# A change to a kernel

A Trainium2 kernel in raw Bass. Each change is traced through the code before it is run; then its result is given, and at the end why.

## The inputs

From the reference program:

~~~python
kernel_name = 'mk_xattn_ffn_d2_seqx_r8_a82b44'
~~~

The reference program's inputs, by name, type and shape:

~~~text
x: float32 [4, 256, 128]
ctx_1024: float32 [4, 512, 128]
mask_BxS2_bf1: bool [4, 512]
mask_1xSxS2_ff0: float32 [1, 256, 512]
L0_xattn_ln_x_g: float32 [128]
L0_xattn_ln_x_b: float32 [128]
L0_xattn_ln_l_g: float32 [128]
L0_xattn_ln_l_b: float32 [128]
L0_xattn_qn_g: float32 [64]
L0_xattn_kn_g: float32 [64]
L0_xattn_Wq: float32 [128, 1024]
L0_xattn_Wkv: float32 [128, 2048]
L0_xattn_Wout: float32 [1024, 128]
L0_xattn_bout: float32 [128]
L0_ffn_group_centroids: float32 [8, 128]
L0_ffn_expert_centroids: float32 [32, 128]
L0_ffn_bias: float32 [32]
L0_ffn_wg: float32 [32, 128, 256]
L0_ffn_wu: float32 [32, 128, 256]
L0_ffn_wd: float32 [32, 256, 128]
L0_ffn_sg: float32 [128, 256]
L0_ffn_su: float32 [128, 256]
L0_ffn_sd: float32 [256, 128]
L1_xattn_kernel_q: float32 [1, 1, 128, 128]
L1_xattn_kernel_k: float32 [1, 1, 128, 128]
L1_xattn_kernel_v: float32 [1, 1, 128, 128]
L1_xattn_bias_q: float32 [128]
L1_xattn_bias_k: float32 [128]
L1_xattn_bias_v: float32 [128]
L1_ffn_Wr: float32 [128, 32]
L1_ffn_br: float32 [32]
L1_ffn_Wg_s: float32 [128, 64]
L1_ffn_bg_s: float32 [64]
L1_ffn_Wu_s: float32 [128, 64]
L1_ffn_bu_s: float32 [64]
L1_ffn_Wd_s: float32 [64, 128]
L1_ffn_bd_s: float32 [128]
L1_ffn_Wg: float32 [32, 128, 64]
L1_ffn_bg: float32 [32, 64]
L1_ffn_Wu: float32 [32, 128, 64]
L1_ffn_bu: float32 [32, 64]
L1_ffn_Wd: float32 [32, 64, 128]
L1_ffn_bd: float32 [32, 128]
~~~

## The kernel

This version passes the check below. Parts that the changes do not touch are left out, as marked.

~~~python
from contextlib import ExitStack
import concourse.bass as bass
from concourse import mybir
def build(nc, A, out):
    f32, bf16, u8, u32 = mybir.dt.float32, mybir.dt.bfloat16, mybir.dt.uint8, mybir.dt.uint32
    ALU = mybir.AluOpType
    ACT = mybir.ActivationFunctionType
    AX = mybir.AxisListType
    P = 128
    NB, S, D = A["x"].shape
    SC = A["ctx_1024"].shape[1]
    XT = NB * S // P
    CT = NB * SC // P
    CTB = SC // P
    QT = S // P
    KT = CTB + QT
    NKEY = KT * P
    DH = A["L0_xattn_qn_g"].shape[0]
    INNER = A["L0_xattn_Wq"].shape[1]
    HP = INNER // P
    NP = NB * HP
    HA = DH + 2
    NE, _, HID = A["L0_ffn_wg"].shape
    NG = A["L0_ffn_group_centroids"].shape[0]
    EG = NE // NG
    K0 = 4
    CAP = int(NB * S / NE * K0 * 1.25)
    HCAP = CAP // 2
    HT = HID // P
    RING = 8
    E2, _, I2 = A["L1_ffn_Wg"].shape
    K1 = 8
    PR = E2 // 2
    NHALF = NB * S // 512
    BIG_NEG = -1.0e30
    ctx = ExitStack()
    with ctx:
        def sb(name, shape, dt=f32):
            return ctx.enter_context(nc.sbuf_tensor(name, shape, dt))
        def sem(name):
            return ctx.enter_context(nc.semaphore(name))
        slots_in = nc.dram_tensor("slots_in", (NE * CAP, D), f32, kind="Internal").ap()
        slots_out = nc.dram_tensor("slots_out", (NE * CAP, D), f32, kind="Internal").ap()
# ... lines 44 to 57 left out
        q_scale = sb("q_scale", [HA, 1])
# ... lines 59 to 97 left out
        kT = [sb(f"kT{p}", [HA, 2, NKEY]) for p in range(2)]
        qT = [sb(f"qT{p}", [HA, 2, S]) for p in range(2)]
        kTb = sb("kTb", [HA, 2, NKEY], bf16)
        qTb = sb("qTb", [HA, 2, S], bf16)
# ... lines 102 to 161 left out
        PS = ctx.enter_context(nc.psum_tensor("PS", [P, 8, 512], f32))
# ... lines 163 to 176 left out
        n_row_dmas = 12
        cur_done = [sem(f"cur_done{p}") for p in range(2)]
        ss_done, kn_done, cast_done = (sem(n) for n in "ss_done kn_done cast_done".split())
        w_filled, w_act, w_dve = sem("w_filled"), sem("w_act"), sem("w_dve")
        m_filled, m_read = sem("m_filled"), sem("m_read")
        st_done, exp_done, pv_done, pool_added, dve_added, sum_done, o_done, rc_done = (
            sem(n) for n in "st_done exp_done pv_done pool_added dve_added sum_done o_done rc_done".split())
# ... lines 184 to 206 left out
        SETUP = ([("vec", "dve")] + [("ctx_raw", "act")] * 4 + [("kp", "act")] * 4
                 + [("vp", "dve")] * 4 + [("cent", "dve")]
                 + [("lat", "dve")] * 2 + [("ctx_n", "dve")] * 4 + [("ff0", "act")] * 2)
        def setup_emptied(f):
            who = SETUP[f - 8][1]
            return who, sum(1 for s in SETUP[:f - 7] if s[1] == who)
        def setup_own(kind, k):
            return [i for i, s in enumerate(SETUP) if s[0] == kind][k]
        def work_fills(s):
            if s > NP - 2:
                return []
            k = s < NP - 2
            return ["V0", "T0", "T1"] + ["K0"] * k + ["V1", "T2", "T3"] + ["K1"] * k + ["R0"]
        PRO = ["K0", "K1", "V0", "V1", "T0", "T1", "T2", "T3", "R0", "K2", "K3"]
        E_BANK, M_BANK, O_BANK = 0, 2, 7
        W_BANK = {name: 4 + k % 3 for k, name in enumerate(work_fills(1))} | {"K2": 4, "K3": 5}
        def by_dve(seq):
            return sum(1 for f in seq if f[0] == "T")
        def by_act(seq):
            return len(seq) - by_dve(seq)
        def until_left(seq, name):
            while seq and W_BANK[seq[-1]] != W_BANK[name]:
                seq = seq[:-1]
            return seq
        def work(n, s, name):
            seq = work_fills(s)
            k = seq.index(name)
            steady = work_fills(1)
            def base(count, m):
                return count(PRO) + count(steady) * m
            before = PRO if s == 0 else work_fills(s - 1)
            at = until_left((before + seq)[:len(before) + k], name)
            who = "dve" if at[-1][0] == "T" else "act"
            count = by_dve if who == "dve" else by_act
            free = (who, base(count, n) - count(before) + count(at))
            return (base(len, n) + k + 1, W_BANK[name], base(by_act, n) + by_act(seq[:k + 1]),
                    base(by_dve, n) + by_dve(seq[:k + 1]), free)
        def work_pro(name):
            k = PRO.index(name)
            at = until_left(PRO[:k], name)
            free = None if not at else ("dve", by_dve(at)) if at[-1][0] == "T" else ("act", by_act(at))
            return k + 1, W_BANK[name], by_act(PRO[:k + 1]), by_dve(PRO[:k + 1]), free
        def pairs(eng, pair):
            pair(0, 0)
            pair(1, 1)
            with eng.Fori(1, NP // 2 - 1) as q:
                pair(2 * q, 2)
                pair(2 * q + 1, 3)
            pair(NP - 2, NP - 2)
            pair(NP - 1, NP - 1)
        block = ctx.enter_context(nc.Block())
        @block.sync
        def _(sp):
# ... lines 260 to 289 left out
            def load_weights(e, r):
                sp.dma_start(w_g[r][:, :], A["L0_ffn_wg"][bass.ds(e, 1)].rearrange("a d h -> (a d) h")) \
                    .then_inc(w_slot[r], 16)
                sp.dma_start(w_u[r][:, :], A["L0_ffn_wu"][bass.ds(e, 1)].rearrange("a d h -> (a d) h")) \
                    .then_inc(w_slot[r], 16)
                sp.dma_start(w_d[r][:, :, :],
                             A["L0_ffn_wd"][bass.ds(e, 1)].rearrange("a (c p) d -> p (a c) d", p=P)) \
                    .then_inc(w_slot[r], 16)
            def load_slots(e, r):
                sp.dma_start(xe[r][:, :, :],
                             slots_in[bass.ds(e * CAP, CAP), :].rearrange("(c p) d -> p c d", p=HCAP)) \
                    .then_inc(x_slot[r], 16)
            def store_y(e, k):
                sp.wait_ge(y_evac, e + 1)
                sp.dma_start(slots_out[bass.ds(e * CAP, CAP), :].rearrange("(c p) d -> p c d", p=HCAP),
                             ye[k % 4][:, :, :]).then_inc(y_stored[k % 4], 16)
            for r in range(RING):
                load_weights(r, r)
            def copy_cur(m, p):
                sp.dma_start(act_cur[p][:, :], actT[:, bass.ds(m // HP, 1), :].rearrange("d a k -> d (a k)")) \
                    .then_inc(cur_done[p], 16)
            sp.wait_ge(s0_dve, sum(1 for s in SETUP if s[1] == "dve"))
            copy_cur(0, 0)
            copy_cur(1, 1)
            sp.wait_ge(w_filled, work_pro("V1")[0])
            copy_cur(2, 0)
            def copy_after(n, s):
                sp.wait_ge(w_filled, work(n, s, "V1")[0])
                copy_cur(n + 3, (s + 1) % 2)
            copy_after(0, 0)
# ... lines 320 to 336 left out
            def load_pair(j, r):
                dst = f_w[r]
                sp.dma_start(dst[:, 0, :, :], A["L1_ffn_Wg"][bass.ds(2 * j, 2)].rearrange("e d i -> d e i")) \
                    .then_inc(f_slot[r], 16)
                sp.dma_start(dst[:, 1, :, :], A["L1_ffn_Wu"][bass.ds(2 * j, 2)].rearrange("e d i -> d e i")) \
                    .then_inc(f_slot[r], 16)
                sp.dma_start(f_wd[r], A["L1_ffn_Wd"][bass.ds(2 * j, 2)].rearrange("e i d -> (e i) d")) \
                    .then_inc(f_slot[r], 16)
# ... lines 345 to 357 left out
        def _(pool):
            g = nc.gpsimd
            pool_n = [0]
            def link(ins):
                pool_n[0] += 1
                ins.then_inc(pool_step, 1)
                pool.wait_ge(pool_step, pool_n[0])
# ... lines 365 to 394 left out
            pool.wait_ge(ld_cent, 32)
            g.tensor_tensor(cent_sq[:, :], cent[:, :], cent[:, :], ALU.mult).then_inc(cent_ss, 1)
            pool.wait_ge(cent_ss, 2)
            link(g.tensor_scalar(cent_n[:, :], cent_n[:, :], 1e-24, None, ALU.max))
            link(g.tensor_tensor(cent_n[:, :], cent_n[:, :], neg_half[0:NG + NE, 0:1], ALU.pow))
            g.tensor_scalar(cent[:, :], cent[:, :], cent_n[:, 0:1], None, ALU.mult).then_inc(cent_ready, 1)
            link(g.memset(pair_sel[:, :, :], 0.0))
            for s in range(3):
# ... lines 403 to 411 left out
            def stand_alone():
                pool.sem_inc(pool_passed, 1)
            def norm_half(m, j, t3_count):
# ... lines 415 to 423 left out
                if j == 0 and t3_count is not None:
                    pool.wait_ge(w_filled, t3_count)
                    stand_alone()
                g.tensor_tensor(
                    kn_aug[:, tiles, :, 0:DH],
                    kq_raw[:, tiles, :].rearrange("p t (h d) -> p t h d", h=2),
                    rk[:, cols].rearrange("p (t h) -> p t h", h=2).unsqueeze(3).broadcast_to([P, 4, 2, DH]),
                    ALU.mult).then_inc(kn_done, 1)
                if j == 0:
                    g.tensor_copy(
# ... lines 434 to 436 left out
            def add(n, s, c):
                pool.wait_ge(exp_done, 6 * n + c + 1)
                if c == 1:
                    if s > 1:
                        pool.wait_ge(sum_done, n - 1)
                    first = pT[0]
                else:
                    pool.wait_ge(pool_added, 3 * n + c - 1)
                    first = p_sum[s % 2]
                stand_alone()
                g.tensor_tensor(p_sum[s % 2][:, :, :], first[:, :, :], pT[c % 3][:, :, :], ALU.add) \
                    .then_inc(pool_added, 1)
# ... lines 449 to 453 left out
            def pair(n, s):
                add(n, s, 1)
                add(n, s, 2)
                if s < NP - 2:
                    norm_half(n + 2, 0, work(n, s, "T3")[0])
                add(n, s, 3)
                if s < NP - 2:
                    norm_half(n + 2, 1, None)
            pairs(pool, pair)
            def ln_pow(k):
                pool.wait_ge(ln_stats, XT * (k + 1))
                link(g.tensor_scalar(ve[:, 0:XT], mv[:, 0:XT, 1], 1e-5, None, ALU.add))
                g.tensor_tensor(rstd[:, 0:XT], ve[:, 0:XT], neg_half[:, 0:XT], ALU.pow).then_inc(ln_rstd, 1)
            ln_pow(0)
            pool.wait_ge(ln_norm, XT)
            g.tensor_tensor(hsq[:, :, :], h_tok[:, :, :], h_tok[:, :, :], ALU.mult).then_inc(hsq_done, 1)
            pool.wait_ge(hsq_done, 2)
            link(g.tensor_scalar(rn[:, :], rn[:, :], 1e-24, None, ALU.max))
# ... lines 472 to 497 left out
        def _(pe):
            t = nc.tensor
            def emptied(free):
                if free is not None:
                    pe.wait_ge(w_act if free[0] == "act" else w_dve, free[1])
            def setup_bank(f):
                if f >= 8:
                    who, n = setup_emptied(f)
                    pe.wait_ge(s0_act if who == "act" else s0_dve, n)
                return f % 8
            pe.wait_ge(consts_ready, 2)
            for f, (kind, _) in enumerate(SETUP):
# ... lines 510 to 545 left out
                last.then_inc(s0_filled, 1)
            pe.wait_ge(s0_act, sum(1 for s in SETUP if s[1] == "act"))
            pe.wait_ge(s0_dve, sum(1 for s in SETUP if s[1] == "dve"))
            def project(m, s, name, info):
                _, bank, _, _, free = info
                emptied(free)
                half = int(name[1]) % 2
                if name[0] == "K" and half == 0:
                    pe.wait_ge(cur_done[s % 2], (m - s % 2) * 8 + 16)
                cols = bass.ds(m % HP * P, P)
                for i in range(2 if name == "V1" else 4):
                    tile_i = 4 * half + i
                    a = 1 if name[0] == "V" else 2 if tile_i >= KT else 0
                    if tile_i >= KT:
                        tile_i -= QT
                    last = t.matmul(PS[:, bank, i * P:(i + 1) * P], act_cur[s % 2][:, tile_i * P:(tile_i + 1) * P],
                                    w_qkv[:, a, cols], start=True, stop=True)
                last.then_inc(w_filled, 1)
            def turn(m, name, info):
                _, bank, _, _, free = info
                emptied(free)
                j = int(name[1])
                if j < 2:
                    pe.wait_ge(kn_done, 3 * m + 2 + j)
                for i in range(4):
                    last = t.transpose(PS[0:HA, bank, i * P:(i + 1) * P],
                                       kn_aug[:, 4 * (j % 2) + i, j // 2, :], ident[:, :])
                last.then_inc(w_filled, 1)
            def maxima(n, s, i):
                h, qt = i // QT, i % QT
                pe.wait_ge(cast_done, 4 * n + 2 * h + 2)
                if not (s == 0 and i == 0):
                    pe.wait_ge(m_read, 4 * n + i)
                for c in range(2):
                    last = t.matmul(PS[:, M_BANK + c, 0:NKEY // 2], qTb[:, h, qt * P:(qt + 1) * P],
                                    kTb[:, h, c * (NKEY // 2):(c + 1) * (NKEY // 2)], start=True, stop=True)
                last.then_inc(m_filled, 1)
            def shift_rows(n, info):
                _, bank, _, _, free = info
                emptied(free)
                pe.wait_ge(m_read, 4 * n + 4)
                for i in range(2 * QT):
                    last = t.matmul(PS[DH:DH + 1, bank, i * P:(i + 1) * P], negm[:, i:i + 1], ident_b[:, :],
                                    start=True, stop=True)
                last.then_inc(w_filled, 1)
            def scores(n, s, c):
                if c == 0:
                    pe.wait_ge(w_act, work_pro("R0")[2] if s == 0 else work(n - 1, s - 1, "R0")[2])
                if not (s == 0 and c < 2):
                    pe.wait_ge(exp_done, 6 * n + c - 1)
                for h in range(2):
                    last = t.matmul(PS[:, E_BANK + c % 2, h * S:(h + 1) * S], kT[s % 2][:, h, c * P:(c + 1) * P],
                                    qT[s % 2][:, h, :], start=True, stop=True)
                last.then_inc(st_done, 1)
            def weigh(n, s, c):
                pe.wait_ge(exp_done, 6 * n + c + 1)
                if c == 0 and s > 0:
                    pe.wait_ge(o_done, n)
                for h in range(2):
                    last = t.matmul(PS[h * DH:(h + 1) * DH, O_BANK, 0:S], v_cur[s % 2][:, c, h, :],
                                    pT[c % 3][:, h, :], start=(c == 0), stop=(c == KT - 1),
                                    skip_group_check=True)
                last.then_inc(pv_done, 1)
            def sums(n, s):
                pe.wait_ge(dve_added, 2 * n + 2)
                for h in range(2):
                    last = t.matmul(PS[h * DH:(h + 1) * DH, O_BANK, S:2 * S], ones_f[:, :],
                                    p_sum[s % 2][:, h, :], start=True, stop=True, skip_group_check=True)
                last.then_inc(sum_done, 1)
# ... lines 615 to 625 left out
            def pair(n, s):
                def w(name):
                    return work(n, s, name)
                last, kq = s > NP - 2, s < NP - 2
                def turns(*names):
                    if not last:
                        for name in names:
                            turn(n + 1, name, w(name))
                def step(name):
                    if name[0] == "V" and not last:
                        project(n + 1, s + 1, name, w(name))
                    if name[0] == "K" and kq:
                        project(n + 2, s + 2, name, w(name))
                def maxima_next(i):
                    if not last:
                        maxima(n + 1, s + 1, i)
                if s > 0:
                    weigh(n - 1, s - 1, 5)
                scores(n, s, 0)
                if s > 0:
                    sums(n - 1, s - 1)
                step("V0")
                scores(n, s, 1)
                turns("T0", "T1")
                scores(n, s, 2)
                weigh(n, s, 0)
                step("K0")
                step("V1")
                maxima_next(0)
                turns("T2", "T3")
                step("K1")
                scores(n, s, 3)
                weigh(n, s, 1)
                maxima_next(1)
                scores(n, s, 4)
                weigh(n, s, 2)
                maxima_next(2)
                weigh(n, s, 3)
                maxima_next(3)
                scores(n, s, 5)
                weigh(n, s, 4)
                if not last:
                    shift_rows(n + 1, w("R0"))
# ... lines 669 to 679 left out
            def turn_h(k):
                for i in range(XT):
                    if i % 4 == 0:
                        pe.wait_ge(ln_norm, XT * k + i + 4)
                    last = t.transpose(PS[:, i // 4, (i % 4) * P:(i % 4 + 1) * P], h_tok[:, i, :], ident[:, :])
                    if i % 4 == 3:
                        last.then_inc(ln_T, 1)
# ... lines 687 to 692 left out
            def shared_up(v):
                j, half = v // 2, v % 2
                if v >= 2:
                    pe.wait_ge(sh_mul, v - 1)
                for a in range(2):
                    last = t.matmul(PS[:, 2 + 2 * a + v % 2, :], w_sh0[:, a, j * P:(j + 1) * P],
                                    hT[:, half * 512:(half + 1) * 512], start=True, stop=True)
                last.then_inc(sh_filled, 1)
# ... lines 701 to 766 left out
            def scores1(i):
                b, c = i // 2, i % 2
                if i >= 2:
                    pe.wait_ge(s2_relu, i - 1)
                for kt in range(2):
                    col = b * SC + (2 * c + kt) * P
                    last = t.matmul(PS[:, 4 + i % 2, kt * S:(kt + 1) * S], kpT[:, col:col + P],
                                    qpT[:, b * S:(b + 1) * S], start=True, stop=True)
                last.then_inc(s2_filled, 1)
            def weigh1(b):
                pe.wait_ge(s2_masked, 2 * b + 2)
                if b >= 2:
                    pe.wait_ge(o2_read, b - 1)
                for qt in range(QT):
                    for kt in range(CTB):
                        last = t.matmul(PS[:, 6 + b % 2, qt * D:(qt + 1) * D], lg[b % 2][:, kt, qt * P:(qt + 1) * P],
                                        vp[:, b * CTB + kt, :], start=(kt == 0), stop=(kt == CTB - 1))
                last.then_inc(o2_filled, 1)
# ... lines 785 to 796 left out
            last.then_inc(r1_filled, 1)
            def up1(v, v0, w_gate, w_up, rows, spread=None):
                half = v0 % 2
                if not (isinstance(v, int) and v < 2):
                    pe.wait_ge(f_h, v - 1)
                cols = hT[:, half * 512:(half + 1) * 512]
                t.matmul(PS[0:rows, 0 + half, :], w_gate, cols, start=True, stop=True)
                last = t.matmul(PS[0:rows, 2 + half, :], w_up, cols, start=True, stop=True)
                if spread is not None:
                    last = t.matmul(PS[:, 4 + half, :], spread, splitT[:, half * 512:(half + 1) * 512],
                                    start=True, stop=True)
                last.then_inc(f_filled, 1)
            def down1(v, half, w, rows, first=False):
                pe.wait_ge(f_h, v + 1)
                for q in range(4):
                    last = t.matmul(PS[:, 6 + half, q * D:(q + 1) * D], f_hT[half][0:rows, q * P:(q + 1) * P], w,
                                    start=(first and q == 0), stop=True, skip_group_check=True)
                last.then_inc(f_acc, 1)
# ... lines 815 to 834 left out
            def unit(j, r, half, down):
                v = 2 * j + 2 + half
                if half == 0:
                    pe.wait_ge(f_slot[r], (j - r) * 12 + 48)
                up1(v, half, f_w[r][:, 0, :, :].rearrange("d e i -> d (e i)"),
                    f_w[r][:, 1, :, :].rearrange("d e i -> d (e i)"), P,
                    spread=pair_sel[:, bass.ds(j, 1), :].rearrange("p a c -> p (a c)"))
                if down:
                    rd = r if half else (r - 1) % 4
                    down1(v - 1, 1 - half, f_wd[rd], P)
# ... lines 845 to 856 left out
        def _(act):
# ... lines 858 to 864 left out
            def row(i, name, lo, n):
                act.dma_start(vec_rows[i:i + 1, lo:lo + n], A[name].rearrange("(a n) -> a n", a=1)) \
                    .then_inc(ld_rows, 16)
# ... lines 868 to 879 left out
            for f, (kind, who) in enumerate(SETUP):
# ... lines 881 to 885 left out
                if kind == "ctx_raw":
                    s_.activation(ctxT[:, 512 * k:512 * (k + 1)], src, ACT.Copy).then_inc(s0_act, 1)
                elif kind == "kp":
                    act.wait_ge(vec_ready, 1)
# ... lines 890 to 892 left out
                    s_.activation(ff0T[:, :, k * P:(k + 1) * P], src.rearrange("p (c q) -> p c q", c=CTB), ACT.Copy) \
                        .then_inc(s0_act, 1)
            def keep_v(s, name, info):
                count, bank, _, _, _ = info
                act.wait_ge(w_filled, count)
                lo, hi = (0, 4) if name == "V0" else (4, KT)
                s_.activation(v_cur[s % 2][:, lo:hi, :, :],
                              PS[:, bank, 0:(hi - lo) * P].rearrange("p (t h d) -> p t h d", t=hi - lo, h=2),
                              ACT.Copy).then_inc(w_act, 1)
            def keep_kq(m, s, j, info):
                count, bank, _, _, _ = info
                act.wait_ge(w_filled, count)
                if j == 0 and s > 0:
                    act.wait_ge(kn_done, 3 * m)
                src = PS[:, bank, :].rearrange("p (t n) -> p t n", t=4)
                s_.activation(kq_sq[:, 4 * j:4 * j + 4, :], src, ACT.Square)
                s_.activation(kq_raw[:, 4 * j:4 * j + 4, :], src, ACT.Copy).then_inc(w_act, 1)
            def cast(s, name, info):
                act.wait_ge(w_dve, info[3])
                h = int(name[1]) // 2
                if int(name[1]) % 2 == 0:
                    s_.activation(kTb[:, h, 0:4 * P], kT[s % 2][:, h, 0:4 * P], ACT.Copy).then_inc(cast_done, 1)
                else:
                    s_.activation(kTb[:, h, 4 * P:6 * P], kT[s % 2][:, h, 4 * P:6 * P], ACT.Copy)
                    s_.activation(qTb[:, h, :], qT[s % 2][:, h, :], ACT.Copy).then_inc(cast_done, 1)
            def keep_rows(s, info):
                count, bank, _, _, _ = info
                act.wait_ge(w_filled, count)
                s_.activation(qT[s % 2][DH:DH + 1, :, :], PS[DH:DH + 1, bank, :].rearrange("p (h q) -> p h q", h=2),
                              ACT.Copy).then_inc(w_act, 1)
            def exps(n, s, c):
                act.wait_ge(st_done, 6 * n + c + 1)
                if not (s == 0 and c < 3):
                    act.wait_ge(pv_done, 6 * n + c - 2)
                    if c in (1, 2):
                        act.wait_ge(dve_added, 2 * n + c - 2)
                    else:
                        act.wait_ge(pool_added, 3 * n + (0, 0, 0, 1, 1, 2)[c])
                s_.activation(pT[c % 3][:, :, :], PS[:, E_BANK + c % 2, :].rearrange("p (h q) -> p h q", h=2),
                              ACT.Exp).then_inc(exp_done, 1)
            for j in range(2):
                keep_kq(0, 0, j, work_pro(f"K{j}"))
            for name in ("V0", "V1"):
                keep_v(0, name, work_pro(name))
            for name in ("T0", "T1", "T2", "T3"):
                cast(0, name, work_pro(name))
            keep_rows(0, work_pro("R0"))
            for j in range(2):
                keep_kq(1, 1, j, work_pro(f"K{2 + j}"))
            def pair(n, s):
                def w(name):
                    return work(n, s, name)
                v, k = s < NP - 1, s < NP - 2
                exps(n, s, 0)
                if v:
                    keep_v(s + 1, "V0", w("V0"))
                exps(n, s, 1)
                if v:
                    cast(s + 1, "T0", w("T0"))
                    cast(s + 1, "T1", w("T1"))
                exps(n, s, 2)
                if k:
                    keep_kq(n + 2, s + 2, 0, w("K0"))
                if v:
                    keep_v(s + 1, "V1", w("V1"))
                if k:
                    keep_kq(n + 2, s + 2, 1, w("K1"))
                if v:
                    cast(s + 1, "T2", w("T2"))
                exps(n, s, 3)
                if v:
                    cast(s + 1, "T3", w("T3"))
                exps(n, s, 4)
                exps(n, s, 5)
                if v:
                    keep_rows(s + 1, w("R0"))
            pairs(act, pair)
            def keep_hT(k):
                for i in range(2):
                    act.wait_ge(ln_T, 2 * k + i + 1)
                    s_.activation(hT[:, 512 * i:512 * (i + 1)], PS[:, i, :], ACT.Copy).then_inc(ln_evac, 1)
            keep_hT(0)
            def shared_silu(v):
                act.wait_ge(sh_filled, v + 1)
                if v >= 2:
                    act.wait_ge(sh_mul, v - 1)
                s_.activation(sg_t[v % 2][:, :], PS[:, 2 + v % 2, :], ACT.Silu).then_inc(sh_silu, 1)
            shared_silu(0)
            shared_silu(1)
            act.wait_ge(top_ready, 1)
            s_.activation(gate[:, :, :], gate[:, :, :], ACT.Exp).then_inc(gexp_done, 1)
            shared_silu(2)
            shared_silu(3)
            def expert(e, k, up, turn_in=True):
                if turn_in:
                    act.wait_ge(t_filled, e + 1)
                    if not (isinstance(e, int) and e < 2):
                        act.wait_ge(gu_filled, e - 1)
                    s_.activation(xeT[k % 2][:, :], PS[:, k % 2, 0:CAP], ACT.Copy).then_inc(xeT_done, 1)
                if up:
                    r = (k - 1) % RING
# ... lines 994 to 1010 left out
            for i in range(2 * NB):
# ... lines 1012 to 1015 left out
                s_.activation(lg[b % 2][:, 2 * c:2 * c + 2, :], PS[:, 4 + i % 2, :].rearrange("p (k q) -> p k q", k=2),
                              ACT.Relu, scale=float(D) ** -0.5).then_inc(s2_relu, 1)
            keep_hT(2)
            act.wait_ge(logits_ready, 1)
            s_.activation(aff2[:, :, :], aff[:, :, :], ACT.Exp, scale=-1.0).then_inc(e1_exp, 1)
            def silu1(v, half, rows, bias):
                act.wait_ge(f_filled, v + 1)
                if not (isinstance(v, int) and v < 2):
                    act.wait_ge(f_h, v - 1)
                act.sem_inc(act_passed, 1)
                s_.activation(f_sg[half][0:rows, :], PS[0:rows, half, :], ACT.Silu, bias=bias).then_inc(f_silu, 1)
            for half in range(2):
                silu1(half, half, I2, vec[0:I2, 8:9])
            for i in range(2):
                act.wait_ge(wT_filled, i + 1)
                s_.activation(wT[:, 512 * i:512 * (i + 1)], PS[0:E2 + 1, 4 + i, :], ACT.Copy).then_inc(wT_ready, 1)
            act.wait_ge(wT_filled, 3)
            s_.activation(splitT[:, :], PS[:, 7, :].bitcast(bf16)[0:96, 0:XT * P], ACT.Copy).then_inc(wT_ready, 1)
            with act.Fori(0, PR) as j:
                for half in range(2):
                    silu1(2 * j + 2 + half, half, P, vec[:, bass.ds(10 + j, 1)])
        @block.vector
        def _(dve):
            v_ = nc.vector
            dve_n = [0]
            def link(ins):
                dve_n[0] += 1
                ins.then_inc(dve_step, 1)
                dve.wait_ge(dve_step, dve_n[0])
            def normalize(dst, src, t):
                return v_.tensor_scalar(dst, src, mv[:, t, 0:1], rstd[:, t:t + 1], ALU.subtract, ALU.mult)
# ... lines 1047 to 1079 left out
            for f, (kind, who) in enumerate(SETUP):
# ... lines 1081 to 1085 left out
                if kind == "vec":
# ... lines 1087 to 1090 left out
                    v_.scalar_tensor_tensor(q_scale[0:DH, :], vec[0:DH, 6:7], float(DH) ** -0.5, vec[0:DH, 7:8],
                                            ALU.mult, ALU.mult).then_inc(s0_dve, 1)
                elif kind == "vp":
                    dve.wait_ge(ld_bc, 64)
# ... lines 1095 to 1099 left out
                elif kind == "lat":
                    v_.tensor_scalar(actT[:, 2 * k:2 * k + 2, SC:NKEY], src.rearrange("p (b s) -> p b s", b=2),
                                     vec[:, 2:3], vec[:, 3:4], ALU.mult, ALU.add).then_inc(s0_dve, 1)
                elif kind == "ctx_n":
                    v_.tensor_scalar(actT[:, k, 0:SC], src, vec[:, 0:1], vec[:, 1:2], ALU.mult, ALU.add) \
                        .then_inc(s0_dve, 1)
            dve.wait_ge(s0_dve, sum(1 for f in SETUP if f[1] == "dve"))
            v_.tensor_scalar(vp[:, :, :], vp[:, :, :], 0.0, None, ALU.max).then_inc(vp_ready, 1)
            def sum_squares(j, w_act_count):
                dve.wait_ge(w_act, w_act_count)
                v_.tensor_reduce(ss[:, 8 * j:8 * j + 8],
                                 kq_sq[:, 4 * j:4 * j + 4, :].rearrange("p t (h d) -> p (t h) d", h=2), AX.X, ALU.add) \
                    .then_inc(ss_done, 1)
            def keep_turned(s, name, info):
                count, bank, _, _, _ = info
                dve.wait_ge(w_filled, count)
                h = int(name[1]) // 2
                if int(name[1]) % 2 == 0:
                    v_.tensor_copy(kT[s % 2][:, h, 0:4 * P], PS[0:HA, bank, :]).then_inc(w_dve, 1)
                else:
                    v_.tensor_copy(kT[s % 2][:, h, 4 * P:6 * P], PS[0:HA, bank, 0:2 * P])
                    v_.tensor_scalar(qT[s % 2][:, h, :], PS[0:HA, bank, 2 * P:4 * P], q_scale[:, 0:1], None,
                                     ALU.mult).then_inc(w_dve, 1)
            def row_maxima(n, i):
                dve.wait_ge(m_filled, 4 * n + i + 1)
                v_.tensor_reduce(negm[:, i:i + 1], PS[:, M_BANK:M_BANK + 2, 0:NKEY // 2], AX.XY, ALU.max,
                                 negate=True).then_inc(m_read, 1)
            def divide(n):
                dve.wait_ge(sum_done, n + 1)
                v_.reciprocal(rcT[:, :], PS[:, O_BANK, S:2 * S]).then_inc(rc_done, 1)
                dve.wait_ge(rc_done, n + 1)
                v_.tensor_tensor(oT[:, bass.ds(n, 1), :].rearrange("p a s -> p (a s)"), PS[:, O_BANK, 0:S],
                                 rcT[:, :], ALU.mult).then_inc(o_done, 1)
            def add(n, s, c):
                dve.wait_ge(exp_done, 6 * n + c + 1)
                if c == 4:
                    dve.wait_ge(pool_added, 3 * n + 3)
                else:
                    dve.wait_ge(dve_added, 2 * n + 1)
                v_.tensor_tensor(p_sum[s % 2][:, :, :], p_sum[s % 2][:, :, :], pT[c % 3][:, :, :], ALU.add) \
                    .then_inc(dve_added, 1)
            for j in range(2):
                sum_squares(j, work_pro(f"K{j}")[2])
            for name in ("T0", "T1", "T2", "T3"):
                keep_turned(0, name, work_pro(name))
            for i in range(4):
                row_maxima(0, i)
            for j in range(2):
                sum_squares(j, work_pro(f"K{2 + j}")[2])
            def pair(n, s):
                v, k = s < NP - 1, s < NP - 2
                if s > 0:
                    add(n - 1, s - 1, 5)
                    divide(n - 1)
                if v:
                    keep_turned(s + 1, "T0", work(n, s, "T0"))
                    keep_turned(s + 1, "T1", work(n, s, "T1"))
                    row_maxima(n + 1, 0)
                    keep_turned(s + 1, "T2", work(n, s, "T2"))
                    keep_turned(s + 1, "T3", work(n, s, "T3"))
                if k:
                    sum_squares(0, work(n, s, "K0")[2])
                if v:
                    row_maxima(n + 1, 1)
                if k:
                    sum_squares(1, work(n, s, "K1")[2])
                if v:
                    row_maxima(n + 1, 2)
                    row_maxima(n + 1, 3)
                add(n, s, 4)
            pairs(dve, pair)
            add(NP - 1, NP - 1, 5)
# ... lines 1172 to 1177 left out
            def layernorm(k):
                for i in range(XT):
                    last = v_.bn_stats(st[:, i, :], x_tok[:, i, :])
                link(last)
                for i in range(XT):
                    v_.bn_aggr(mv[:, i, :], st[:, i, :]).then_inc(ln_stats, 1)
                dve.wait_ge(ln_rstd, k + 1)
                for i in range(XT):
                    normalize(h_tok[:, i, :], x_tok[:, i, :], i).then_inc(ln_norm, 1)
# ... lines 1187 to 1242 left out
            link(v_.scalar_tensor_tensor(posk[:, :, :], keep[:, :, :], -1e6, slot_f[:, :, :], ALU.mult, ALU.add))
            v_.tensor_scalar(dest_in[:, :, :], posk[:, :, :], 1e6, None, ALU.add).then_inc(dest_ready, 1)
            link(v_.tensor_tensor(gate[:, :, :], gate[:, :, :], keep[:, :, :], ALU.mult))
            for v in range(4):
                j, half = v // 2, v % 2
                dve.wait_ge(sh_silu, v + 1)
                v_.tensor_tensor(hsT[:, j, half * 512:(half + 1) * 512], sg_t[v % 2][:, :], PS[:, 4 + v % 2, :],
                                 ALU.mult).then_inc(sh_mul, 1)
            for i in range(2):
                dve.wait_ge(sh_down, i + 1)
# ... lines 1253 to 1310 left out
            v_.tensor_tensor(w_tok[:, :, 0:E2], aff[:, :, :], tsum[:, :].unsqueeze(2).broadcast_to([P, XT, E2]),
                             ALU.mult).then_inc(w_tok_ready, 1)
            dve.wait_ge(w_tok_ready, 1)
            link(v_.tensor_copy(split[:, :, 0, :], w_tok[:, :, 0:E2]))
# ... lines 1315 to 1337 left out
            for i in range(XT):
                dve.wait_ge(f_acc, 2 * PR + 2 if i >= 4 else 2 * PR + 1)
                v_.tensor_tensor(h_tok[:, i, :], x_tok[:, i, :], PS[:, 6 + i // 4, (i % 4) * D:(i % 4 + 1) * D],
                                 ALU.add).then_inc(out_ready, 1)
def kernel(**inputs):
# ... lines 1343 to 1347 left out
    for name, value in inputs.items():
        a = np.ascontiguousarray(value)
        arrays[f"in_{name}"] = a
        aps[name] = nc.dram_tensor(f"in_{name}", a.shape, mybir.dt.from_np(a.dtype), kind="ExternalInput").ap()
    out = nc.dram_tensor("out_x", arrays["in_x"].shape, mybir.dt.float32, kind="ExternalOutput").ap()
# ... lines 1353 to 1356 left out
~~~

## The check

Each version is built for the chip and then run in the instruction-level simulator with its race detector on. The run must end, and the outputs must be finite and agree with the reference within bounds. A version can fail by a data race, a semaphore race, a deadlock, NaN or inf, wrong values, a read of memory that it has not written, or a refusal by the build. The simulator fills memory that was never written with NaN and refuses most reads of bytes that still belong to an earlier tile.

## Change 1, to the kernel above

~~~diff
--- before.py
+++ after.py
@@ -177,7 +177,7 @@
         n_row_dmas = 12
         cur_done = [sem(f"cur_done{p}") for p in range(2)]
         ss_done, kn_done, cast_done = (sem(n) for n in "ss_done kn_done cast_done".split())
-        w_filled, w_act, w_dve = sem("w_filled"), sem("w_act"), sem("w_dve")
+        w_filled, w_act = sem("w_filled"), sem("w_act")
         m_filled, m_read = sem("m_filled"), sem("m_read")
         st_done, exp_done, pv_done, pool_added, dve_added, sum_done, o_done, rc_done = (
             sem(n) for n in "st_done exp_done pv_done pool_added dve_added sum_done o_done rc_done".split())
@@ -216,36 +216,23 @@
             if s > NP - 2:
                 return []
             k = s < NP - 2
-            return ["V0", "T0", "T1"] + ["K0"] * k + ["V1", "T2", "T3"] + ["K1"] * k + ["R0"]
+            return ["T0", "T1", "V0", "T2", "T3", "V1"] + ["K0", "K1"] * k + ["R0"]
         PRO = ["K0", "K1", "V0", "V1", "T0", "T1", "T2", "T3", "R0", "K2", "K3"]
         E_BANK, M_BANK, O_BANK = 0, 2, 7
         W_BANK = {name: 4 + k % 3 for k, name in enumerate(work_fills(1))} | {"K2": 4, "K3": 5}
-        def by_dve(seq):
-            return sum(1 for f in seq if f[0] == "T")
-        def by_act(seq):
-            return len(seq) - by_dve(seq)
         def until_left(seq, name):
             while seq and W_BANK[seq[-1]] != W_BANK[name]:
                 seq = seq[:-1]
             return seq
         def work(n, s, name):
-            seq = work_fills(s)
-            k = seq.index(name)
-            steady = work_fills(1)
-            def base(count, m):
-                return count(PRO) + count(steady) * m
-            before = PRO if s == 0 else work_fills(s - 1)
-            at = until_left((before + seq)[:len(before) + k], name)
-            who = "dve" if at[-1][0] == "T" else "act"
-            count = by_dve if who == "dve" else by_act
-            free = (who, base(count, n) - count(before) + count(at))
-            return (base(len, n) + k + 1, W_BANK[name], base(by_act, n) + by_act(seq[:k + 1]),
-                    base(by_dve, n) + by_dve(seq[:k + 1]), free)
+            steady, before = len(work_fills(1)), PRO if s == 0 else work_fills(s - 1)
+            k = work_fills(s).index(name)
+            at = until_left(before + work_fills(s)[:k], name)
+            base = len(PRO) + steady * n
+            return base + k + 1, W_BANK[name], base - len(before) + len(at)
         def work_pro(name):
             k = PRO.index(name)
-            at = until_left(PRO[:k], name)
-            free = None if not at else ("dve", by_dve(at)) if at[-1][0] == "T" else ("act", by_act(at))
-            return k + 1, W_BANK[name], by_act(PRO[:k + 1]), by_dve(PRO[:k + 1]), free
+            return k + 1, W_BANK[name], len(until_left(PRO[:k], name)) or None
         def pairs(eng, pair):
             pair(0, 0)
             pair(1, 1)
@@ -499,7 +486,7 @@
             t = nc.tensor
             def emptied(free):
                 if free is not None:
-                    pe.wait_ge(w_act if free[0] == "act" else w_dve, free[1])
+                    pe.wait_ge(w_act, free)
             def setup_bank(f):
                 if f >= 8:
                     who, n = setup_emptied(f)
@@ -547,7 +534,7 @@
             pe.wait_ge(s0_act, sum(1 for s in SETUP if s[1] == "act"))
             pe.wait_ge(s0_dve, sum(1 for s in SETUP if s[1] == "dve"))
             def project(m, s, name, info):
-                _, bank, _, _, free = info
+                _, bank, free = info
                 emptied(free)
                 half = int(name[1]) % 2
                 if name[0] == "K" and half == 0:
@@ -562,7 +549,7 @@
                                     w_qkv[:, a, cols], start=True, stop=True)
                 last.then_inc(w_filled, 1)
             def turn(m, name, info):
-                _, bank, _, _, free = info
+                _, bank, free = info
                 emptied(free)
                 j = int(name[1])
                 if j < 2:
@@ -581,7 +568,7 @@
                                     kTb[:, h, c * (NKEY // 2):(c + 1) * (NKEY // 2)], start=True, stop=True)
                 last.then_inc(m_filled, 1)
             def shift_rows(n, info):
-                _, bank, _, _, free = info
+                _, bank, free = info
                 emptied(free)
                 pe.wait_ge(m_read, 4 * n + 4)
                 for i in range(2 * QT):
@@ -590,7 +577,7 @@
                 last.then_inc(w_filled, 1)
             def scores(n, s, c):
                 if c == 0:
-                    pe.wait_ge(w_act, work_pro("R0")[2] if s == 0 else work(n - 1, s - 1, "R0")[2])
+                    pe.wait_ge(w_act, work_pro("R0")[0] if s == 0 else work(n - 1, s - 1, "R0")[0])
                 if not (s == 0 and c < 2):
                     pe.wait_ge(exp_done, 6 * n + c - 1)
                 for h in range(2):
@@ -644,22 +631,22 @@
                 scores(n, s, 0)
                 if s > 0:
                     sums(n - 1, s - 1)
+                turns("T0", "T1")
                 step("V0")
                 scores(n, s, 1)
-                turns("T0", "T1")
+                turns("T2", "T3")
                 scores(n, s, 2)
                 weigh(n, s, 0)
+                maxima_next(0)
+                step("V1")
+                weigh(n, s, 1)
                 step("K0")
-                step("V1")
-                maxima_next(0)
-                turns("T2", "T3")
+                maxima_next(1)
+                scores(n, s, 3)
                 step("K1")
-                scores(n, s, 3)
-                weigh(n, s, 1)
-                maxima_next(1)
-                scores(n, s, 4)
                 weigh(n, s, 2)
                 maxima_next(2)
+                scores(n, s, 4)
                 weigh(n, s, 3)
                 maxima_next(3)
                 scores(n, s, 5)
@@ -893,31 +880,37 @@
                     s_.activation(ff0T[:, :, k * P:(k + 1) * P], src.rearrange("p (c q) -> p c q", c=CTB), ACT.Copy) \
                         .then_inc(s0_act, 1)
             def keep_v(s, name, info):
-                count, bank, _, _, _ = info
+                count, bank, _ = info
                 act.wait_ge(w_filled, count)
                 lo, hi = (0, 4) if name == "V0" else (4, KT)
                 s_.activation(v_cur[s % 2][:, lo:hi, :, :],
                               PS[:, bank, 0:(hi - lo) * P].rearrange("p (t h d) -> p t h d", t=hi - lo, h=2),
                               ACT.Copy).then_inc(w_act, 1)
             def keep_kq(m, s, j, info):
-                count, bank, _, _, _ = info
+                count, bank, _ = info
                 act.wait_ge(w_filled, count)
                 if j == 0 and s > 0:
                     act.wait_ge(kn_done, 3 * m)
                 src = PS[:, bank, :].rearrange("p (t n) -> p t n", t=4)
                 s_.activation(kq_sq[:, 4 * j:4 * j + 4, :], src, ACT.Square)
                 s_.activation(kq_raw[:, 4 * j:4 * j + 4, :], src, ACT.Copy).then_inc(w_act, 1)
-            def cast(s, name, info):
-                act.wait_ge(w_dve, info[3])
+            def keep_turned(s, name, info):
+                count, bank, _ = info
+                act.wait_ge(w_filled, count)
                 h = int(name[1]) // 2
                 if int(name[1]) % 2 == 0:
-                    s_.activation(kTb[:, h, 0:4 * P], kT[s % 2][:, h, 0:4 * P], ACT.Copy).then_inc(cast_done, 1)
+                    s_.activation(kTb[:, h, 0:4 * P], PS[0:HA, bank, :], ACT.Copy).then_inc(cast_done, 1)
+                    s_.activation(kT[s % 2][:, h, 0:4 * P], PS[0:HA, bank, :], ACT.Copy).then_inc(w_act, 1)
                 else:
-                    s_.activation(kTb[:, h, 4 * P:6 * P], kT[s % 2][:, h, 4 * P:6 * P], ACT.Copy)
-                    s_.activation(qTb[:, h, :], qT[s % 2][:, h, :], ACT.Copy).then_inc(cast_done, 1)
+                    src_k, src_q = PS[0:HA, bank, 0:2 * P], PS[0:HA, bank, 2 * P:4 * P]
+                    s_.activation(kTb[:, h, 4 * P:6 * P], src_k, ACT.Copy)
+                    s_.activation(qTb[:, h, :], src_q, ACT.Copy, scale=q_scale[:, 0:1]).then_inc(cast_done, 1)
+                    s_.activation(kT[s % 2][:, h, 4 * P:6 * P], src_k, ACT.Copy)
+                    s_.activation(qT[s % 2][:, h, :], src_q, ACT.Copy, scale=q_scale[:, 0:1]).then_inc(w_act, 1)
             def keep_rows(s, info):
-                count, bank, _, _, _ = info
+                count, bank, _ = info
                 act.wait_ge(w_filled, count)
+                act.wait_ge(w_act, count - 1)
                 s_.activation(qT[s % 2][DH:DH + 1, :, :], PS[DH:DH + 1, bank, :].rearrange("p (h q) -> p h q", h=2),
                               ACT.Copy).then_inc(w_act, 1)
             def exps(n, s, c):
@@ -935,7 +928,7 @@
             for name in ("V0", "V1"):
                 keep_v(0, name, work_pro(name))
             for name in ("T0", "T1", "T2", "T3"):
-                cast(0, name, work_pro(name))
+                keep_turned(0, name, work_pro(name))
             keep_rows(0, work_pro("R0"))
             for j in range(2):
                 keep_kq(1, 1, j, work_pro(f"K{2 + j}"))
@@ -945,23 +938,21 @@
                 v, k = s < NP - 1, s < NP - 2
                 exps(n, s, 0)
                 if v:
-                    keep_v(s + 1, "V0", w("V0"))
+                    keep_turned(s + 1, "T0", w("T0"))
+                    keep_turned(s + 1, "T1", w("T1"))
                 exps(n, s, 1)
                 if v:
-                    cast(s + 1, "T0", w("T0"))
-                    cast(s + 1, "T1", w("T1"))
+                    keep_v(s + 1, "V0", w("V0"))
+                    keep_turned(s + 1, "T2", w("T2"))
+                    keep_turned(s + 1, "T3", w("T3"))
                 exps(n, s, 2)
-                if k:
-                    keep_kq(n + 2, s + 2, 0, w("K0"))
                 if v:
                     keep_v(s + 1, "V1", w("V1"))
                 if k:
+                    keep_kq(n + 2, s + 2, 0, w("K0"))
+                exps(n, s, 3)
+                if k:
                     keep_kq(n + 2, s + 2, 1, w("K1"))
-                if v:
-                    cast(s + 1, "T2", w("T2"))
-                exps(n, s, 3)
-                if v:
-                    cast(s + 1, "T3", w("T3"))
                 exps(n, s, 4)
                 exps(n, s, 5)
                 if v:
@@ -1110,16 +1101,6 @@
                 v_.tensor_reduce(ss[:, 8 * j:8 * j + 8],
                                  kq_sq[:, 4 * j:4 * j + 4, :].rearrange("p t (h d) -> p (t h) d", h=2), AX.X, ALU.add) \
                     .then_inc(ss_done, 1)
-            def keep_turned(s, name, info):
-                count, bank, _, _, _ = info
-                dve.wait_ge(w_filled, count)
-                h = int(name[1]) // 2
-                if int(name[1]) % 2 == 0:
-                    v_.tensor_copy(kT[s % 2][:, h, 0:4 * P], PS[0:HA, bank, :]).then_inc(w_dve, 1)
-                else:
-                    v_.tensor_copy(kT[s % 2][:, h, 4 * P:6 * P], PS[0:HA, bank, 0:2 * P])
-                    v_.tensor_scalar(qT[s % 2][:, h, :], PS[0:HA, bank, 2 * P:4 * P], q_scale[:, 0:1], None,
-                                     ALU.mult).then_inc(w_dve, 1)
             def row_maxima(n, i):
                 dve.wait_ge(m_filled, 4 * n + i + 1)
                 v_.tensor_reduce(negm[:, i:i + 1], PS[:, M_BANK:M_BANK + 2, 0:NKEY // 2], AX.XY, ALU.max,
@@ -1139,33 +1120,25 @@
                 v_.tensor_tensor(p_sum[s % 2][:, :, :], p_sum[s % 2][:, :, :], pT[c % 3][:, :, :], ALU.add) \
                     .then_inc(dve_added, 1)
             for j in range(2):
-                sum_squares(j, work_pro(f"K{j}")[2])
-            for name in ("T0", "T1", "T2", "T3"):
-                keep_turned(0, name, work_pro(name))
+                sum_squares(j, work_pro(f"K{j}")[0])
             for i in range(4):
                 row_maxima(0, i)
             for j in range(2):
-                sum_squares(j, work_pro(f"K{2 + j}")[2])
+                sum_squares(j, work_pro(f"K{2 + j}")[0])
             def pair(n, s):
                 v, k = s < NP - 1, s < NP - 2
                 if s > 0:
                     add(n - 1, s - 1, 5)
                     divide(n - 1)
                 if v:
-                    keep_turned(s + 1, "T0", work(n, s, "T0"))
-                    keep_turned(s + 1, "T1", work(n, s, "T1"))
-                    row_maxima(n + 1, 0)
-                    keep_turned(s + 1, "T2", work(n, s, "T2"))
-                    keep_turned(s + 1, "T3", work(n, s, "T3"))
+                    for i in range(3):
+                        row_maxima(n + 1, i)
                 if k:
-                    sum_squares(0, work(n, s, "K0")[2])
+                    sum_squares(0, work(n, s, "K0")[0])
                 if v:
-                    row_maxima(n + 1, 1)
+                    row_maxima(n + 1, 3)
                 if k:
-                    sum_squares(1, work(n, s, "K1")[2])
-                if v:
-                    row_maxima(n + 1, 2)
-                    row_maxima(n + 1, 3)
+                    sum_squares(1, work(n, s, "K1")[0])
                 add(n, s, 4)
             pairs(dve, pair)
             add(NP - 1, NP - 1, 5)
~~~

### Trace

1. Hunks, in order.
- `w_dve` goes; `w_act` is to count every fill of banks 4 to 6.
- `work_fills` becomes T0 T1 V0 T2 T3 V1 K0 K1 R0. `work` and `work_pro` return (count, bank, free). `emptied` waits on `w_act`.
- `project`, `turn` and `shift_rows` unpack three values; `scores` waits on `w_act` at R0's fill count.
- The PE `pair` is reordered.
- ACT: `cast` becomes `keep_turned`, reading PSUM and writing kTb, kT, qTb, qT. `keep_rows` gains `act.wait_ge(w_act, count - 1)`. The ACT `pair` is reordered.
- DVE loses `keep_turned`; `sum_squares` waits on index 0; row maxima and sums are reordered.

2. Does fill order equal evacuation order? One semaphore now stands for position, so this must hold. PE pair: `turns("T0","T1")`, V0, `turns("T2","T3")`, V1, K0, K1, R0. ACT pair: T0 T1, V0 T2 T3, V1 K0, K1, R0. Both equal `work_fills`. The ACT prologue is K0 K1 V0 V1 T0..T3 R0 K2 K3, equal to PRO. The PE prologue calls are left out and untouched. Each ACT evacuation increments `w_act` once, on its last instruction. The Trainium skill's TensorE page calls the ACT queue strict FIFO, so value k means fill k has been read.

3. Bank counts. Steady: T0 4, T1 5, V0 6, T2 4, T3 5, V1 6, K0 4, K1 5, R0 6; K2 4, K3 5. Prologue frees: K0, K1, V0 None; V1 3; T0 1; T1 2; T2 5; T3 6; R0 4; K2 7; K3 8. Pair 0 has base 11: T0 waits 10 (K2), T1 11 (K3), V0 9 (R0), T2 12, T3 13, V1 14, K0 15, K1 16, R0 17. Pair 1 has base 20: T0 waits 20-9+7 = 18, which is K0 of pair 0. Pair NP-2 has no K, and R0 is its seventh fill, so `scores(NP-1, ., 0)` waits 11+9(NP-2)+7. All name the previous user of the bank, so PE never writes a bank that ACT still reads.

4. Data reads of kT and qT. DVE wrote them before; now ACT does, all before R0's evacuation. `scores` at c == 0 waits for R0's count (9 for pair 0, 20 for pair 1), which covers them.

5. Overwrites. kT[(s+1)%2] was last read by `scores(n-1, ., 5)`. PE issues that before T0 of pair n, its matmuls complete in program order, and ACT waits for T0's `w_filled`. kTb and qTb were last read by `maxima(n, ., 3)` in pair n-1, also before T0. v_cur[(s+1)%2] was last read by `weigh(n-1, ., 5)` at the head of pair n, before V0. Each is ordered.

6. Is row DH of qT safe? `keep_turned` writes all 66 rows and `keep_rows` rewrites row 64. Both are now on ACT, and queue order alone is weak ground for that. `act.wait_ge(w_act, count - 1)` waits 8 in the prologue and 19 in pair 0, after T1 and T3 completed. Only ACT increments this semaphore, so no foreign increment can satisfy the wait.

7. New operand `scale=q_scale[:, 0:1]`. The skill's ScalarE page allows a per-partition pointer scale, and the bias stays immediate. The shape [66,1] matches `PS[0:HA, ...]`. Rows 0 to 63 are written with `.then_inc(s0_dve, 1)`; PE waits for the full `s0_dve` before projecting, and ACT waits for `w_filled` after that, so the read is ordered. The writer of rows 64 and 65 is in left-out lines, and DVE formerly read the same bytes. Output to bf16 goes to SBUF, so the PSUM write-dtype rule is not touched. The values are the product DVE used to form, rounded once to bf16.

8. `cast_done`: one increment per T, four per pair. `maxima(n+1, ., 0)` waits 4(n+1)+2, that is T0 and T1; i=2 waits 4(n+1)+4, T2 and T3. The right halves are covered. Incrementing before kT is written matters to no reader, since maxima read only kTb and qTb.

9. act_cur. SP waits for V1 of pair n, then loads n+3 into parity s+1. K0 and K1, now after V1, use parity s+2, the other buffer. In pair 0, K0 waits `cur_done[0]` at 2*8+16 = 32, the second copy, issued after prologue V1. The next K0 on parity s+1 comes in pair n+1. No overlap.

10. kq buffers and pool. ACT's K0 waits `kn_done` 3(n+2), the end of `norm_half(n+1)`; K1 follows it. `sum_squares` waits for K0 or K1's position (18, 19 in pair 0), exactly the evacuated data. The pool's wait at `work(n, s, "T3")[0]` is 16 in pair 0, after the last transpose of kn_aug. The body of `norm_half` is partly left out and unchanged.

11. Deadlock, middle pair n.
- T1 on PE needs `kn_done` 3(n+1)+3: `norm_half(n+1, 1)`, fed by K1 of pair n-1, evacuated after exps 3 there. No later PE work is needed.
- `sums(n-1)` needs DVE adds 4 and 5; add 4 needs pool add 3, after `norm_half(n+1, 0)`, fed by K0 of pair n-1.
- T2 needs T0's evacuation, after exps 0. ACT's exps 1 needs scores 1, issued before T2.
- V1 needs V0's; K1 needs T3's, before exps 2. weigh 2 needs exps 2, which needs `dve_added` 2n, met at DVE's pair head.
- DVE waits on maxima 0, 1, 2 before `sum_squares(0)`. Maxima 2 sits behind weigh 2 and casts T2, T3, none of which needs that sum.
- exps 3 needs scores 3, weigh 0 and pool add 1, which precedes `norm_half(n+2, 0)`. K1's evacuation follows.
- weigh 3 needs exps 3, then maxima 3. DVE then takes K1's sum, and add 4 waits for pool add 3. exps 5 needs pool add 2, earlier than `norm_half`.
The chain advances. In pair 0 the sums are absent; in NP-2 K is absent on every engine; in NP-1 only scores, exps, weighs, adds, and the sums and divide of NP-2 remain.

12. Other banks. weigh 0 still waits `o_done` n before bank 7. Scores still wait exp c-2 for banks 0 and 1. Maxima wait `m_read` for banks 2 and 3; with DVE in order 0,1,2,3, each reaches 4(n+1)+i.

13. Removed waits. DVE's `w_filled` waits went with its accesses; its remaining reads of kq_sq, M_BANK and O_BANK have their own waits. No printed line still names `w_dve`, `by_act`, `by_dve` or info index 2 or 3 as a count.

14. Weighing. No race, stale count or cycle was found. The riskiest new access is ACT's rewrite of qT row 64 over its own earlier writes, closed by `act.wait_ge(w_act, count - 1)`; next is the merged bank count, closed by equal orders on PE and ACT. Remaining doubt lies in left-out lines and the origin of q_scale's last two rows. The forecast is a pass.

Verdict before the run: it passes the check (chance of passing: 88 in 100).

### Result

The version passed the check.

## Why change 1 passed

A near version failed with a data race:

~~~text
RaceCondition: Single-core race (core 0)
WRITE(qT0) without proper synchronization with prior op WRITE(qT0) which is Activation instruction #48, but this WRITE is only synchronized with Activation instructions through #46.
Prior Instruction I-2871 : ACT Activation out=[dt.float32@qT0_set+256:[[512, 66], [1, 256]]] in=[dt.float32@PS_set+2816:[[4096, 66], [1, 256]], 0, dt.float32@q_scale_set:[[1, 66], [1, 1]], 0] func=ActivationFunctionType.Copy  update:S[w_act]++1
Current Instruction I-2873 : ACT Activation wait:S[w_filled]>=9 out=[dt.float32@qT0_set+32768:[[512, 1], [1, 512]]] in=[dt.float32@PS_set+265216:[[4096, 1], [1, 512]], 0, 1, 0] func=ActivationFunctionType.Copy  update:S[w_act]++1
~~~

From that version to this one:

~~~diff
--- before.py
+++ after.py
@@ -911,4 +911,5 @@
                 count, bank, _ = info
                 act.wait_ge(w_filled, count)
+                act.wait_ge(w_act, count - 1)
                 s_.activation(qT[s % 2][DH:DH + 1, :, :], PS[DH:DH + 1, bank, :].rearrange("p (h q) -> p h q", h=2),
                               ACT.Copy).then_inc(w_act, 1)
~~~

The change moves the evacuation of the turned fills from DVE to ACT. ACT now writes qT twice: `keep_turned` writes all 66 partitions, then `keep_rows` rewrites row `DH` (64). Before the change DVE did the 66-partition writes and ACT wrote only row 64, and ACT's `cast` waited with `act.wait_ge(w_dve, info[3])` before `keep_rows` ran. That wait is gone.

The new `act.wait_ge(w_act, count - 1)` takes its place. In the prologue R0 has count 9, so ACT waits for 8. Only ACT increments `w_act`, and the eighth increment is the one on T3's last qT write.

The near version lacks only this line. Its message pairs I-2871, the write through `q_scale` to `qT0_set+256` on 66 partitions with `S[w_act]++1`, with I-2873, the one-partition write at `qT0_set+32768`. That offset is 64 × 512, row 64. I-2873 carries only `S[w_filled]>=9`, which PE raises and which says nothing of ACT instruction #48.

The deciding rule comes from the message: the checker does not take ACT's queue order as completion of an earlier write. The Trainium skill's PSUM page calls the ScalarE queue strict FIFO. Whether the near version would go wrong on a chip is not run.

The other risk, one count for all fills, is closed in the pairs because PE's order and ACT's order there both equal `work_fills`. ACT's prologue order equals `PRO`; PE's prologue calls are in left-out lines.

The trace in hindsight. The forecast was right. Step 6 decided it: it found the double write of row 64, refused queue order as cover, and closed it with the wait at 8 in the prologue and 19 in pair 0. Both recount correctly from counts 9 and 20. The bank waits in step 3, the `cur_done` value 32 in step 9 and the `kn_done` values in steps 10 and 11 also recount.

Step 2 rested on left-out lines for PE's prologue order, step 7 for the writer of the last two `q_scale` rows, and step 10 for part of `norm_half`. The pass settles these for the checker: no race, unwritten read or wrong value arose from them. It settles nothing about the chip.

To carry over. When evacuations move from one engine to another that later overwrites part of the same buffer, check that the second write is ordered behind the last of the first writes by a wait that covers it or an explicit drain. A wait on the PSUM fill does not order two writes of the evacuating engine unless a wait of the filling engine before that fill covers the first of them, directly or through another engine.
